# A change to a kernel

A Trainium2 kernel in raw Bass. Each change is traced through the code before it is run; then its result is given, and at the end why.

## The inputs

From the reference program:

~~~python
kernel_name = 'mk_seq_preln_d1_jaxref_r8_72e79f'
~~~

The reference program's inputs, by name, type and shape:

~~~text
L0_attn_x: float32 [2, 1024, 128]
L0_attn_W_attn: float32 [128, 384]
L0_attn_b_attn: float32 [384]
L0_attn_W_proj: float32 [128, 128]
L0_attn_b_proj: float32 [128]
L0_ffn_Wg: float32 [8, 128]
L0_ffn_W1: float32 [8, 512, 128]
L0_ffn_b1: float32 [8, 512]
L0_ffn_Wo: float32 [128, 256]
L0_ffn_bo: float32 [128]
~~~

## The kernel

This version passes the check below. Parts that the changes do not touch are left out, as marked.

~~~python
import concourse.bass as bass
from concourse import mybir
from contextlib import ExitStack
F32 = mybir.dt.float32
F32R = mybir.dt.float32r
U32 = mybir.dt.uint32
ALU = mybir.AluOpType
ACT = mybir.ActivationFunctionType
AX = mybir.AxisListType
P = 128
B, T, C = 2, 1024, 128
H, DH = 16, 8
WIN, POOLED, LEVELS = 64, 8, 4
NB = T // WIN
GH = 4
NG = H // GH
UNITS = B * NG
LK = LEVELS * POOLED
TT = T // P
SLOTS = 3
HR = GH * DH
SR = SLOTS * HR
E, HID = 8, 256
TOPK = 2
LN_EPS, GATE_EPS = 1e-5, 1e-9
QSCALE = 1.0 / float(DH) ** 0.5
PAD = WIN
C_IDENT = 0
C_BAND = C_IDENT + P
C_PADMASK = C_BAND + WIN
C_POOLW = C_PADMASK + NB * LK
C_DEN = C_POOLW + 1
C_IOTA = C_DEN + GH * DH
C_ONES = C_IOTA + E
C_SPREAD = C_ONES + P
C_ALLONE = C_SPREAD + P
C_SEL = C_ALLONE + 1
C_HEAD = C_SEL + 2
C_COLS = C_HEAD + GH
def shape_constants(np):
# ... lines 41 to 46 left out
    c[:, C_PADMASK:C_PADMASK + NB * LK] = real
    weight = POOLED * 2.0 ** ((np.arange(P) % LK) // POOLED)
    c[:, C_POOLW] = weight
    for j in range(GH):
        c[j * LK:(j + 1) * LK, C_DEN + j * DH:C_DEN + (j + 1) * DH] = weight[:LK, None]
    c[:, C_IOTA:C_IOTA + E] = np.arange(E)
    c[0:2, C_ONES:C_ONES + P] = 1.0
    c[0:H, C_SPREAD:C_SPREAD + C] = np.arange(C)[None, :] // DH == np.arange(H)[:, None]
    c[:, C_ALLONE] = 1.0
    c[0, C_SEL], c[1, C_SEL + 1] = 1.0, 1.0
    for r in range(SR + 2 * GH):
        c[r, C_HEAD + r % GH] = 1.0
    return c
GENERAL = {"bias", "xT", "qk", "kp", "v", "pv", "guard", "shiftT", "spread", "proj", "w1", "w2", "x2T", "gatelog", "hidT", "y"}
ACT_LAST = {"v", "hidT"}
ACT_FIRST = {"xT", "qk", "w1", "x2T"}
LAG = 3
GUARD_AT = [2, 0, 0, 4, 2, 0, 0]
HEADS_AT = {(u, (5 if u == NG - 1 else 6) + j): [(u + 2, j)] for u in range(UNITS - 2) if u + 2 != NG for j in range(GH)}
HEADS_AT.update({(NG - 1, 0): [(NG, 0), (NG, 1)], (NG - 1, 1): [(NG, 2), (NG, 3)]})
SPU = 2 + NB // 2
def schedule():
    s = [("stat", 0, 0), ("stat", 0, 1), ("apply", 0, 0), ("apply", 0, 1), ("weights",), ("xT", 0, 0), ("xT", 0, 1), ("bias",), ("pool", 0)]
    s += [("qk", 0, 0, 0), ("qk", 0, 0, 1), ("kp", 0), ("qk", 0, 1, 0), ("qk", 0, 1, 1), ("constants",), ("weight columns",)]
    s += [*[("heads", 0, j) for j in range(GH)], ("v", 0, 0), *[("guard", 0, m) for m in range(4)], ("shift", 0), ("shiftT", 0)]
    s += [*[("heads", 1, j) for j in range(GH)], ("v", 0, 1)]
    unmasked, local, norms = [], [], []
    def mask():
        s.append(("mask",) + unmasked.pop(0))
    def attend():
        u, k = local.pop(0)
        s.append(("out", u, k))
        if k % 4 == 1 and norms:
            s.append(norms.pop(0))
        if k % 4 == 3:
            norms.append(("norm", u, k // 4))
    beside = {
        0: {1: [("pv", 0)], 5: [("stat", 1, 0)], 7: [("apply", 1, 0), ("stat", 1, 1)], 9: [("apply", 1, 1)]},
        1: {6: [("xT", 1, 0)], 8: [("xT", 1, 1)]},
        2: {4: [("qk", 1, 0, 0)], 5: [("pool", 1)], 6: [("qk", 1, 0, 1)], 7: [("kp", 1)], 8: [("qk", 1, 1, 0)], 9: [("qk", 1, 1, 1)]},
        3: {7: [("v", 1, 0)], 8: [("v", 1, 1)]},
        4: {3: [("norm", NG - 1, 1)], 6: [("rden", 0)], 8: [("spread", 0, 0), ("spread", 0, 1)], 9: [("proj", 0, 0), ("proj", 0, 1)]},
        5: {5: [("stat2", 0, 0)], 7: [("apply2", 0, 0)]},
        6: {0: [("x2T", 0, 0)], 4: [("stat2", 0, 1)], 6: [("apply2", 0, 1), ("w2",)], 8: [("x2T", 0, 1)], 9: [("gatelog", 0, 0)]},
        7: {0: [("gatelog", 0, 1)], 1: [("gatelog", 0, 2)], 2: [("gatelog", 0, 3)],
            3: [("gate", 0, 0)], 5: [("gate", 0, 1)], 7: [("gate", 0, 2)], 9: [("gate", 0, 3)]}}
    for i in range(E):
        beside[UNITS - 1].setdefault(i + 1, []).append(("w1", i))
    for u in range(UNITS):
        for i in range(SPU):
            s.append(("score", u, i))
            if unmasked:
                mask()
            if i >= 2:
                local.append((u, i - 2))
                unmasked.append((u, i - 2))
            if len(local) > LAG:
                attend()
            s += beside.get(u, {}).get(i, [])
            s += [("heads",) + h for h in HEADS_AT.get((u, i), [])]
            if u + 1 < UNITS:
                first = GUARD_AT[u]
                if first <= i < first + 4:
                    s.append(("guard", u + 1, i - first))
                if i == first + 3:
                    s.append(("shift", u + 1))
                if i == first + 4:
                    s.append(("shiftT", u + 1))
        if u % NG == NG - 1:
            mask()
            while local:
                if len(local) == 1 and u == NG - 1:
                    s.append(("pv", 1))
                attend()
            if u == UNITS - 1:
                s += norms
            norms.clear()
    beside = {(0, 3): [("rden", 1)], (1, 6): [("spread", 1, 0)], (2, 2): [("spread", 1, 1)], (2, 7): [("proj", 1, 0)], (3, 2): [("proj", 1, 1)],
              (3, 4): [("stat2", 1, 0)], (4, 2): [("apply2", 1, 0)], (4, 3): [("stat2", 1, 1)], (4, 6): [("x2T", 1, 0)], (5, 1): [("apply2", 1, 1)],
              (5, 4): [("x2T", 1, 1)], (5, 6): [("gatelog", 1, 0)], (5, 7): [("gatelog", 1, 1)], (6, 0): [("gatelog", 1, 2)], (6, 1): [("gatelog", 1, 3)],
              (6, 2): [("gate", 1, 0)], (6, 5): [("gate", 1, 1)], (7, 1): [("gate", 1, 2)], (7, 4): [("gate", 1, 3)]}
    for t in range(B * TT):
        for e in range(E):
            s.append(("hidden", t, e))
            s += beside.get((t, e), [])
            if t and e == 5:
                s.append(("hidT", t - 1))
            if t and e == 7:
                s.append(("y", t - 1))
    return s + [("hidT", B * TT - 1), ("y", B * TT - 1)]
SCHEDULE = schedule()
GEN = [s for s in SCHEDULE if s[0] in GENERAL]
GEN_AT = {s: n for n, s in enumerate(GEN)}
GEN_BANKS = 3
SCORE_BANKS = 3
HID_BANKS = 5
P_RING = 5
SIG_RING = 3
TMP_RING = 5
STAGES = 4
LN_TILES = TT // 2
def build(nc, x_d, wattn_d, battn_d, wproj_d, bproj_d, wg_d, w1_d, b1_d, wo_d, bo_d, const_d, out_d):
    ctx = ExitStack()
    with ctx:
        def sb(name, shape, dt=F32):
            return ctx.enter_context(nc.sbuf_tensor(name, shape, dt))
        def sem(name):
            return ctx.enter_context(nc.semaphore(name))
        const = sb("const", [P, C_COLS])
        ident = const[:, C_IDENT:C_IDENT + P]
        band = const[:, C_BAND:C_BAND + WIN]
        rows2 = sb("rows2", [2, NB * LK + P], F32R)
        bv2 = sb("bv2", [2, C], F32R)
        bv_raw = sb("bv_raw", [2, C])
        bv_hi = sb("bv_hi", [2, C], F32R)
        bv_lo = sb("bv_lo", [2, C])
        xres = sb("xres", [P, B * TT, C])
        xnorm = sb("xnorm", [P, B * TT, C])
        attT = sb("attT", [P, T])
        denom = sb("denom", [P, T])
        wattn = attT[:, 0:3 * C]
# ... lines 168 to 175 left out
        bias_col = sb("bias_col", [P, 2])
        wproj = sb("wproj", [P, C])
        bproj_b = sb("bproj_b", [P, C])
        bo_b = sb("bo_b", [P, C])
        xT_hi = sb("xT_hi", [P, PAD + T], F32R)
        xT_lo = sb("xT_lo", [P, PAD + T], F32R)
        pool_sum = [sb(f"pool_sum{l}", [P, T // (POOLED << l)]) for l in range(LEVELS)]
        xpool = sb("xpool", [P, NB, LEVELS, POOLED])
# ... lines 184 to 221 left out
        wgT_lo = sb("wgT_lo", [P, E], F32R)
        x2T = [(xT_hi, xT_lo), (kst[0], kst[1])]
        glog = sb("glog", [P, TT, E])
        gtop = sb("gtop", [P, TT, 8])
        gidx = sb("gidx", [P, TT, 8], U32)
        gidx_f = sb("gidx_f", [P, TT, TOPK])
        gexp = sb("gexp", [P, TT, E])
        gsel = sb("gsel", [P, 2, TT, E])
        gsum = sb("gsum", [P, 4, TT])
        comb = sb("comb", [P, B * TT, E])
        csum = sb("csum", [P, B * TT])
        ring = [work[:, i * HID:(i + 1) * HID] for i in range(SIG_RING + TMP_RING + 4)]
        sig, gtmp = ring[0:SIG_RING], ring[SIG_RING:SIG_RING + TMP_RING]
        gacc = ring[SIG_RING + TMP_RING:SIG_RING + TMP_RING + 2]
        hidT = [r.rearrange("p (a q) -> p a q", a=2) for r in ring[SIG_RING + TMP_RING + 2:]]
        ybias = sb("ybias", [P, C])
        yout = [sb(f"yout{i}", [P, C]) for i in range(2)]
        bank = [ctx.enter_context(nc.psum_tensor(f"bank{i}", [P, 512], F32)) for i in range(8)]
        def gen_bank(step):
            return bank[5 + GEN_AT[step] % GEN_BANKS]
        x_in = [sem(f"x_in{b}") for b in range(3)]
        const_in, wattn_in, late_in = sem("const_in"), sem("wattn_in"), sem("late_in")
        w1_in = [sem(f"w1_in{i}") for i in range(STAGES)]
        cst_ready = sem("cst_ready")
        mask_done = sem("mask_done")
        xt_ready = sem("xt_ready")
        den_in, rden_ready, rden_in = sem("den_in"), sem("rden_ready"), sem("rden_in")
        zero_ready = sem("zero_ready")
        heads_ready = sem("heads_ready")
        wqkv_ready = sem("wqkv_ready")
        gen_full = sem("gen_full")
        gen_hi = sem("gen_hi")
        gen_dve = sem("gen_dve")
        gen_act = sem("gen_act")
        veps_ready, rstd_ready, xn_ready, ln2_ready = sem("veps_ready"), sem("rstd_ready"), sem("xn_ready"), sem("ln2_ready")
        nmr_ready = sem("nmr_ready")
        xb_ready = sem("xb_ready")
        pool_ready, shift_ready = sem("pool_ready"), sem("shift_ready")
        qst_in = [sem(f"qst_in{i}") for i in range(2)]
        kst_in = [sem(f"kst_in{i}") for i in range(2)]
        qmk_in = [sem(f"qmk_in{i}") for i in range(2)]
        pv_act = sem("pv_act")
        pkm_ready = sem("pkm_ready")
        shift_in = [sem(f"shift_in{i}") for i in range(2)]
        pks_in = sem("pks_in")
        score_full, exp_done, out_done, norm_done, vaug_ready = (sem(n) for n in ("score_full", "exp_done", "out_done", "norm_done", "vaug_ready"))
        w1_fixed, wg_fixed = sem("w1_fixed"), sem("wg_fixed")
        gl_ready, gsub_ready, gexp_ready, comb_ready = (sem(n) for n in ("gl_ready", "gsub_ready", "gexp_ready", "comb_ready"))
        hid_full, sig_done, hid_done, acc_done = (sem(n) for n in ("hid_full", "sig_done", "hid_done", "acc_done"))
        out_sent = [sem(f"out_sent{i}") for i in range(2)]
        dve_step, pool_step = sem("dve_step"), sem("pool_step")
        def wait_gen_done(eng, step):
            kind = step[0] in ACT_LAST
            n = sum((s[0] in ACT_LAST) == kind for s in GEN[:GEN_AT[step] + 1])
            eng.wait_ge(gen_act if kind else gen_dve, n)
        def wait_gen_full(eng, step):
            eng.wait_ge(gen_full, GEN_AT[step] + 1)
        def wait_gen_hi(eng, step):
            eng.wait_ge(gen_hi, sum(s[0] in ACT_FIRST for s in GEN[:GEN_AT[step] + 1]))
        def wait_unit_loads(eng, u, *sems):
            for pair, n in sems:
                eng.wait_ge(pair[u % 2], 16 * n * (u // 2 + 1))
        def pv_part(eng, bk, ci, j):
            src = slice(ci * LK, (ci + 1) * LK)
            out = vpool[j * LK:(j + 1) * LK, ci:NB:4, :, j * DH:(j + 1) * DH]
            val = bk[src, :].rearrange("p (c g x) -> p c g x", c=4, g=NG)[:, :, :, j * DH:(j + 1) * DH]
            weight = const[src, C_POOLW:C_POOLW + 1]
            if ci >= 2:
                return eng.activation(out, val, ACT.Copy, scale=weight)
            return eng.tensor_scalar(out, val, weight, None, ALU.mult)
        PV_PARTS = [(ci, j) for ci in range(2) for j in range(GH)]
        QST, KST, QMK, SHIFT = (qst_in, 3), (kst_in, 3), (qmk_in, 4), (shift_in, 2)
        block = ctx.enter_context(nc.Block())
        @block.sync
        def _(sp):
# ... lines 297 to 305 left out
            sp.dma_start(wg_raw[:, :], wg_d).then_inc(late_in, 16)
            def move(dst, src):
                return sp.dma_start(dst.bitcast(F32), src.bitcast(F32))
            def load_w1(n):
                sp.dma_start(w1_stage[n % STAGES], w1_d[n].rearrange("(t p) c -> p t c", p=P)).then_inc(w1_in[n % STAGES], 16)
            def load_queries(u):
                b, g, s = u // NG, u % NG, u % 2
                rows = slice(g * HR, (g + 1) * HR)
                wait_gen_done(sp, ("qk", b, 0, 1))
                if u >= 2:
                    sp.wait_ge(score_full, (u - 2) * SPU + 2)
                    wait_unit_loads(sp, u - 2, QMK)
                for n, src in enumerate((q_hi, q_hi, q_lo)):
                    move(qst[s][n * HR:(n + 1) * HR, :], src[rows, :]).then_inc(qst_in[s], 16)
            def load_pooled(u):
                b, g, s = u // NG, u % NG, u % 2
                rows = slice(g * HR, (g + 1) * HR)
                if u:
                    sp.wait_ge(pkm_ready, GH * u)
                wait_gen_done(sp, ("kp", b))
                for n, src in enumerate((kpool_hi, kpool_lo, kpool_hi)):
                    move(pks[n * HR:(n + 1) * HR, :], src[rows, :]).then_inc(pks_in, 16)
            def load_stacks(u):
                load_queries(u)
                load_pooled(u)
            def load_keys(u):
                g, s = u % NG, u % 2
                rows = slice(g * HR, (g + 1) * HR)
                wait_gen_done(sp, ("qk", u // NG, 1, 1))
                if u >= 2:
                    sp.wait_ge(score_full, (u - 1) * SPU)
                for n, src in enumerate((k_hi, k_lo, k_hi)):
                    move(kst[s][n * HR:(n + 1) * HR, PAD:], src[rows, :]).then_inc(kst_in[s], 16)
            def load_head_queries(u):
                s = u % 2
                wait_unit_loads(sp, u, QST)
                if u < 2:
                    sp.wait_ge(zero_ready, 2 * u + 2)
                for j in range(GH):
                    move(qmk[s][j:SR:GH, j, :], qst[s][j:SR:GH, :]).then_inc(qmk_in[s], 16)
            def load_local(u):
                load_keys(u)
                load_head_queries(u)
            def load_shift(u):
                s = u % 2
                wait_gen_done(sp, ("shiftT", u))
                move(qmk[s][SR:SR + 2, :, :], nshiftT[:, :]).then_inc(shift_in[s], 16)
                move(qst[s][SR:SR + 2 * GH, :], nshiftT[:, :]).then_inc(shift_in[s], 16)
            def load_denominators(b):
                sp.wait_ge(norm_done, 2 * NG * (b + 1))
                sp.dma_start(dcomp[:, :], denom[0:P:DH, :]).then_inc(den_in, 16)
            def load_reciprocals(b):
                sp.wait_ge(rden_ready, b + 1)
                sp.dma_start(rden, dcomp[:, :]).then_inc(rden_in, 16)
# ... lines 360 to 398 left out
        def _(gp):
            steps = [0]
            def then(ins):
                steps[0] += 1
                ins.then_inc(pool_step, 1)
                gp.wait_ge(pool_step, steps[0])
            then(gp.memset(nhalf[:, :], -0.5))
            def rstd_of(n):
                cols = slice(LN_TILES * (n % 2), LN_TILES * (n % 2 + 1))
                gp.wait_ge(veps_ready, n + 1)
                gp.tensor_tensor(rstd[:, cols], veps[:, cols], nhalf[:, cols], ALU.pow).then_inc(rstd_ready, 1)
                if n >= 2 * B:
                    gp.wait_ge(rstd_ready, n + 1)
                    then(gp.tensor_tensor(nmr[:, cols], mv[:, cols, 0], rstd[:, cols], ALU.mult))
                    gp.tensor_scalar(nmr[:, cols], nmr[:, cols], -1.0, None, ALU.mult).then_inc(nmr_ready, 1)
            def add_bproj(b):
                gp.wait_ge(xn_ready, 2 * (b + 1))
                gp.wait_ge(late_in, 80)
                gp.tensor_tensor(xres[:, b * TT:(b + 1) * TT, :], xres[:, b * TT:(b + 1) * TT, :],
                                 bproj_b[:, :].unsqueeze(1).broadcast_to([P, TT, C]), ALU.add).then_inc(xb_ready, 1)
# ... lines 419 to 431 left out
            def blank_keys(i):
                then(gp.memset(kst[i][:, 0:PAD].bitcast(F32), 0.0))
                gp.memset(kst[i][SR:SR + 2, :].bitcast(F32), 1.0).then_inc(zero_ready, 1)
                gp.wait_ge(zero_ready, 2 * i + 1)
            def blank_queries(i):
                gp.memset(qmk[i][:, :, :].bitcast(F32), 0.0).then_inc(zero_ready, 1)
                gp.wait_ge(zero_ready, 2 * i + 2)
# ... lines 439 to 455 left out
            def fix_w1(n):
                st = w1_stage[n % STAGES]
                wait_gen_done(gp, ("bias",))
                gp.wait_ge(w1_in[n % STAGES], 16 * (n // STAGES + 1))
                then(gp.tensor_tensor(st[:, :, 0:C - 1], st[:, :, 0:C - 1], st[:, :, C - 1:C].broadcast_to([P, 4, C - 1]), ALU.subtract))
                gp.tensor_copy(st[:, :, C - 1:C], b1_col[:, 4 * n:4 * n + 4].unsqueeze(2)).then_inc(w1_fixed, 1)
            adds = 0
            for step in SCHEDULE:
                if step[0] == "norm":
                    hu = 2 * step[1] + step[2]
                    if hu + 2 < 2 * UNITS and hu + 2 != UNITS and hu + 2 != UNITS + 1:
                        values_of(hu + 2)
                elif step[0] in ("stat", "stat2") and step[1:] != (0, 0) and step != ("stat", 0, 1) or step == ("stat2", 0, 0):
                    rstd_of(n_ln)
                    n_ln += 1
                elif step == ("apply", 1, 1):
                    add_bproj(1)
                elif step == ("v", 1, 1):
                    values_of(UNITS)
                    values_of(UNITS + 1)
                elif step == ("x2T", 0, 0):
                    gp.wait_ge(late_in, 80)
                    then(gp.tensor_tensor(wg_raw[:, 0:C - 1], wg_raw[:, 0:C - 1], wg_raw[:, C - 1:C].broadcast_to([E, C - 1]), ALU.subtract))
                    gp.memset(wg_raw[:, C - 1:C], 0.0).then_inc(wg_fixed, 1)
                elif step == ("gatelog", 0, 1):
                    for n in range(STAGES):
                        fix_w1(n)
                elif step[0] == "w1" and step[1] >= STAGES:
                    fix_w1(step[1])
                elif step[0] == "hidden" and step[2] > 0:
                    _, t, e = step
                    gp.wait_ge(hid_done, t * E + e + 1)
                    if e > 1:
                        gp.wait_ge(acc_done, adds)
                    adds += 1
                    gp.tensor_tensor(gacc[t % 2][:, :], gacc[t % 2][:, :], gtmp[(adds - 1) % TMP_RING][:, :], ALU.add).then_inc(acc_done, 1)
        @block.scalar
        def _(act):
            act.dma_start(wattn[:, :], wattn_d).then_inc(wattn_in, 16)
            act.dma_start(bias_row[:, :], battn_d.rearrange("(a n) -> a n", a=1)).then_inc(wattn_in, 16)
            act.dma_start(b1_rows, b1_d.rearrange("e (t p) -> (e t) p", p=P)).then_inc(wattn_in, 16)
            act.dma_start(bv_raw[:, :], battn_d[2 * C:3 * C].partition_broadcast(2)).then_inc(wattn_in, 16)
            act.wait_ge(const_in, 16)
            for i in range(2):
                act.activation(pkm[i][SR:SR + 2 * GH, :, :, :],
                               const[SR:SR + 2 * GH, C_HEAD:C_HEAD + GH].unsqueeze(1).unsqueeze(3).broadcast_to([2 * GH, NB, GH, LK]),
                               ACT.Copy).then_inc(heads_ready, 1)
            sc = lo = hn = 0
            for step in SCHEDULE:
                kind = step[0]
                if kind == "xT":
                    _, b, n = step
                    wait_gen_full(act, step)
                    if b:
                        wait_gen_full(act, ("pv", 0))
                    act.activation(xT_hi[:, PAD + 512 * n:PAD + 512 * (n + 1)], gen_bank(step)[:, :], ACT.Copy).then_inc(gen_hi, 1)
                elif kind == "qk":
                    _, b, t, n = step
                    wait_gen_full(act, step)
                    if b == 0:
                        wait_gen_done(act, ("bias",))
                    if b:
                        wait_unit_loads(act, NG - 1, QST, KST)
                        wait_unit_loads(act, NG - 2, QST, KST)
                    act.activation(arena[:, 2 * t, 512 * n:512 * (n + 1)], gen_bank(step)[:, :], ACT.Identity,
                                   bias=bias_col[:, t:t + 1]).then_inc(gen_hi, 1)
                elif kind == "v":
                    _, b, n = step
                    wait_gen_full(act, step)
                    if b:
                        act.wait_ge(vaug_ready, UNITS)
                    full = gen_bank(step)[:, :].rearrange("p (w c) -> p w c", w=4)
                    act.activation(vwin[:, 8 * n + 1:8 * n + 8:2, :], full, ACT.Copy)
                    act.activation(vwin[WIN:P, 8 * n:8 * n + 7:2, :], full[0:WIN], ACT.Copy)
                    k = 4 if n == 0 else 3
                    act.activation(vwin[0:WIN, 8 * n + 2:8 * n + 2 * k + 1:2, :], full[WIN:P, 0:k, :], ACT.Copy).then_inc(gen_act, 1)
                elif kind == "w1":
                    n = step[1]
                    wait_gen_full(act, step)
                    act.activation(w1T_hi[:, n, :], gen_bank(step)[:, :], ACT.Copy).then_inc(gen_hi, 1)
                elif kind == "x2T":
                    _, b, n = step
                    wait_gen_full(act, step)
                    act.activation(x2T[b][0][:, PAD + 512 * n:PAD + 512 * (n + 1)], gen_bank(step)[:, :], ACT.Copy).then_inc(gen_hi, 1)
                elif kind == "pv":
                    b = step[1]
# ... lines 542 to 578 left out
                elif kind == "norm":
# ... lines 580 to 584 left out
                    act.activation(attT[rows, cols], bank[3 + hu % 2][0:32, :], ACT.Copy)
                    act.activation(denom[rows, cols], bank[3 + hu % 2][32:64, :], ACT.Copy).then_inc(norm_done, 1)
                elif kind == "gate" and step[2] == 0:
                    act.wait_ge(gsub_ready, step[1] + 1)
                    act.activation(gexp[:, :, :], gexp[:, :, :], ACT.Exp).then_inc(gexp_ready, 1)
                elif kind == "hidden":
# ... lines 591 to 593 left out
                    if hn >= SIG_RING:
                        act.wait_ge(hid_done, hn - SIG_RING + 1)
                    act.activation(sig[hn % SIG_RING][:, :], bank[hn % HID_BANKS][:, HID:2 * HID], ACT.Sigmoid).then_inc(sig_done, 1)
                    hn += 1
# ... lines 598 to 605 left out
        def _(dve):
            steps = [0]
            def then(ins):
                steps[0] += 1
                ins.then_inc(dve_step, 1)
                dve.wait_ge(dve_step, steps[0])
# ... lines 612 to 626 left out
            def normalise(tiles):
                o = LN_TILES * (lns[1] % 2)
                lns[1] += 1
                dve.wait_ge(rstd_ready, lns[1])
                for i, t in enumerate(tiles):
                    ins = dve.tensor_scalar(xnorm[:, t, :], xres[:, t, :], mv[:, o + i, 0:1], rstd[:, o + i:o + i + 1], ALU.subtract, ALU.mult)
                return ins
            def tiles_of(b, n):
                return range(b * TT + 4 * n, b * TT + 4 * n + 4)
            lns = [0, 0]
            def by_d(ap):
                return ap.rearrange("p (g j d) -> p g d j", g=NG, j=GH)
            def by_row(ap):
                return ap.rearrange("p (g d j) -> p g d j", g=NG, j=GH)
            def weights():
                dve.wait_ge(wattn_in, 64)
                dve.tensor_scalar(by_row(bias_perm[:, 0:C]), by_d(bias_row[:, 0:C]), QSCALE, None, ALU.mult)
                dve.tensor_copy(by_row(bias_perm[:, C:2 * C]), by_d(bias_row[:, C:2 * C]))
                dve.tensor_scalar(by_row(wqkv[:, 0:C]), by_d(wattn[:, 0:C]), QSCALE, None, ALU.mult)
                dve.tensor_copy(by_row(wqkv[:, C:2 * C]), by_d(wattn[:, C:2 * C]))
                then(dve.tensor_copy(wqkv[:, 2 * C:3 * C], wattn[:, 2 * C:3 * C]))
                then(dve.tensor_copy(wqkv_hi[:, :], wqkv[:, :]))
                dve.tensor_tensor(wqkv_lo[:, :], wqkv[:, :], wqkv_hi[:, :].bitcast(F32), ALU.subtract).then_inc(wqkv_ready, 1)
            def constants():
                dve.wait_ge(const_in, 16)
                dve.tensor_copy(rows2[:, 0:NB * LK], const[0:2, C_PADMASK:C_PADMASK + NB * LK])
                dve.tensor_copy(rows2[:, NB * LK:NB * LK + P], const[0:2, C_ONES:C_ONES + P])
                then(dve.tensor_copy(bv_hi[:, :], bv_raw[:, :]))
                then(dve.tensor_tensor(bv_lo[:, :], bv_raw[:, :], bv_hi[:, :].bitcast(F32), ALU.subtract))
                then(dve.tensor_scalar(bv_lo[:, :], bv_lo[:, :], const[0:2, C_SEL + 1:C_SEL + 2], None, ALU.mult))
                dve.scalar_tensor_tensor(bv2[:, :], bv_hi[:, :].bitcast(F32), const[0:2, C_SEL:C_SEL + 1], bv_lo[:, :], ALU.mult, ALU.add)\
                   .then_inc(cst_ready, 1)
            def weight_columns():
                then(dve.tensor_copy(vpool[:, :, :, 32:64].rearrange("p c g d -> p (c g) d"),
                                     const[:, C_DEN:C_DEN + 32].unsqueeze(1).broadcast_to([P, NB * NG, 32])))
            def gate(b, part):
                tiles = slice(b * TT, (b + 1) * TT)
                if part == 0:
                    wait_gen_done(dve, ("gatelog", b, 3))
                    for t in range(TT):
                        ins = dve.max(gtop[:, t, :], glog[:, t, :])
                    then(ins)
                    dve.tensor_tensor(gexp[:, :, :], glog[:, :, :], gtop[:, :, 0:1].broadcast_to([P, TT, E]), ALU.subtract).then_inc(gsub_ready, 1)
                if part == 1:
                    for t in range(TT):
# ... lines 672 to 685 left out
                if part == 3:
# ... lines 687 to 690 left out
                    then(dve.tensor_reduce(csum[:, tiles], comb[:, tiles, :], AX.X, ALU.add))
            dve.memset(xT_hi[:, 0:PAD].bitcast(F32), 0.0)
            dve.memset(xT_lo[:, 0:PAD].bitcast(F32), 0.0)
            dve.memset(vpool[:, :, :, 0:32].rearrange("p c g d -> p (c g) d"), 0.0)
            then(dve.memset(xpool[:, :, :, :], 0.0))
            hn = lo = 0
            for step in SCHEDULE:
                kind = step[0]
                if kind in GENERAL and kind not in ACT_LAST:
                    bk = gen_bank(step)
                    (wait_gen_hi if kind in ACT_FIRST else wait_gen_full)(dve, step)
                if kind == "bias":
                    dve.tensor_copy(bias_col[:, :], bk[:, 0:2])
                    dve.tensor_copy(b1_col[:, :], bk[:, P:P + 4 * E]).then_inc(gen_dve, 1)
                elif kind == "weights":
                    weights()
                elif kind == "constants":
                    constants()
                elif kind == "weight columns":
                    weight_columns()
                elif kind == "stat":
                    _, b, n = step
                    dve.wait_ge(x_in[n if b == 0 else 2], 16)
                    statistics(tiles_of(b, n))
                elif kind == "apply":
                    normalise(tiles_of(*step[1:])).then_inc(xn_ready, 1)
                elif kind == "xT":
                    _, b, n = step
                    if b:
                        dve.wait_ge(pool_ready, b)
                    cols = slice(PAD + 512 * n, PAD + 512 * (n + 1))
                    dve.tensor_tensor(xT_lo[:, cols], bk[:, :], xT_hi[:, cols].bitcast(F32), ALU.subtract).then_inc(xt_ready, 1)
                    dve.tensor_reduce(pool_sum[0][:, 64 * n:64 * (n + 1)], bk[:, :].rearrange("p (a k) -> p a k", k=POOLED), AX.X, ALU.add)\
                       .then_inc(gen_dve, 1)
                elif kind == "pool":
                    wait_gen_done(dve, ("xT", step[1], 1))
                    for l in range(1, LEVELS):
                        pair = pool_sum[l - 1][:, :].rearrange("p (a two) -> p a two", two=2)
                        then(dve.tensor_tensor(pool_sum[l][:, :], pair[:, :, 0], pair[:, :, 1], ALU.add))
                    for l in range(LEVELS):
                        rep = 1 << l
                        n = NB // rep - 1
                        ins = dve.tensor_scalar(xpool[:, rep:NB, l, :].rearrange("p (a r) k -> p a r k", r=rep),
                                                pool_sum[l][:, 0:n * POOLED].rearrange("p (a k) -> p a k", k=POOLED)
                                                .unsqueeze(2).broadcast_to([P, n, rep, POOLED]),
                                                1.0 / (POOLED * rep), None, ALU.mult)
                    then(ins)
                    then(dve.tensor_copy(xpool_hi[:, :, :], xpool[:, :, :, :].rearrange("p c l k -> p c (l k)")))
                    dve.tensor_tensor(xpool_lo[:, :, :], xpool[:, :, :, :].rearrange("p c l k -> p c (l k)"),
                                      xpool_hi[:, :, :].bitcast(F32), ALU.subtract).then_inc(pool_ready, 1)
                elif kind == "qk":
                    _, b, t, n = step
                    cols = slice(512 * n, 512 * (n + 1))
                    dve.scalar_tensor_tensor(arena[:, 2 * t + 1, cols], bk[:, :], bias_col[:, t:t + 1],
                                             arena[:, 2 * t, cols].bitcast(F32), ALU.add, ALU.subtract).then_inc(gen_dve, 1)
                elif kind == "kp":
                    b = step[1]
                    if b:
# ... lines 749 to 751 left out
                    then(dve.tensor_copy(kpool_hi[:, :], kpool[:, :]))
                    dve.tensor_tensor(kpool_lo[:, :], kpool[:, :], kpool_hi[:, :].bitcast(F32), ALU.subtract).then_inc(gen_dve, 1)
                elif kind == "pv":
                    b = step[1]
# ... lines 756 to 759 left out
                    dve.wait_ge(pv_act, b + 1)
                    pv_part(dve, bk, *PV_PARTS[-1]).then_inc(gen_dve, 1)
                elif kind == "guard":
                    _, u, m = step
                    if u and m == 0:
                        dve.wait_ge(shift_ready, u)
                    sc = bk[:, :].rearrange("p (i c j l k) -> p i c j l k", i=2, c=2, l=LEVELS, k=POOLED)
# ... lines 767 to 770 left out
                    dve.tensor_reduce(mx[0:WIN, :, :], sc[0:WIN, :, 0, :, 0, :], AX.X, ALU.max)
                    dve.tensor_reduce(mx[WIN:P, :, :], sc[WIN:P, :, 1, :, 0, :], AX.X, ALU.max).then_inc(gen_dve, 1)
                elif kind == "shift":
                    u = step[1]
# ... lines 775 to 781 left out
                elif kind == "shiftT":
                    u = step[1]
                    if u:
                        wait_unit_loads(dve, u - 1, SHIFT)
                    dve.tensor_copy(nshiftT[:, :], bk[0:2 * GH * TT, 0:P]).then_inc(gen_dve, 1)
                elif kind == "mask":
                    _, u, k = step
# ... lines 789 to 796 left out
                elif kind == "spread":
                    _, b, h = step
                    cols = slice(512 * h, 512 * (h + 1))
                    dve.wait_ge(norm_done, 2 * NG * (b + 1))
                    dve.tensor_tensor(attT[:, cols], attT[:, cols], bk[:, :], ALU.mult).then_inc(gen_dve, 1)
                elif kind == "proj":
                    _, b, n = step
                    tiles = slice(b * TT + 4 * n, b * TT + 4 * n + 4)
                    dve.wait_ge(xb_ready, b + 1)
                    dve.tensor_tensor(xres[:, tiles, :], xres[:, tiles, :], bk[:, :].rearrange("p (t c) -> p t c", t=4), ALU.add)\
                       .then_inc(gen_dve, 1)
                elif kind == "stat2":
                    _, b, n = step
                    wait_gen_done(dve, ("proj", b, n))
                    statistics(tiles_of(b, n))
                elif kind == "w1":
                    dve.tensor_tensor(w1T_lo[:, step[1], :], bk[:, :], w1T_hi[:, step[1], :].bitcast(F32), ALU.subtract).then_inc(gen_dve, 1)
                elif kind == "w2":
                    dve.tensor_copy(woT[:, :, :], bk[:, 0:HID].rearrange("p (a c) -> p a c", a=2))
                    then(dve.tensor_copy(wgT[:, :], bk[:, HID:HID + E]))
                    then(dve.tensor_copy(wgT_hi[:, :], wgT[:, :]))
                    dve.tensor_tensor(wgT_lo[:, :], wgT[:, :], wgT_hi[:, :].bitcast(F32), ALU.subtract).then_inc(gen_dve, 1)
                elif kind == "x2T":
                    _, b, n = step
                    cols = slice(PAD + 512 * n, PAD + 512 * (n + 1))
                    dve.tensor_tensor(x2T[b][1][:, cols], bk[:, :], x2T[b][0][:, cols].bitcast(F32), ALU.subtract).then_inc(gen_dve, 1)
                elif kind == "gatelog":
                    n = step[2]
                    dve.tensor_copy(glog[:, 2 * n:2 * n + 2, :], bk[:, 2 * n * E:(2 * n + 2) * E].rearrange("p (t e) -> p t e", e=E)).then_inc(gen_dve, 1)
                elif kind == "gate":
                    gate(*step[1:])
                elif kind == "hidden":
# ... lines 829 to 834 left out
                    else:
                        m = t * (E - 1) + e - 1
                        if m >= TMP_RING:
                            dve.wait_ge(acc_done, m - TMP_RING + 1)
                        dst = gtmp[m % TMP_RING]
                    dve.scalar_tensor_tensor(dst[:, :], bank[hn % HID_BANKS][:, 0:HID], comb[:, t, e:e + 1], sig[hn % SIG_RING][:, :],
                                             ALU.mult, ALU.mult).then_inc(hid_done, 1)
                    hn += 1
                elif kind == "y":
# ... lines 844 to 848 left out
                    then(dve.scalar_tensor_tensor(ybias[:, :], bo_b[:, :], csum[:, t:t + 1], xres[:, t, :], ALU.mult, ALU.add))
                    dve.tensor_tensor(yout[t % 2][:, :], ybias[:, :], bk[:, 0:C], ALU.add).then_inc(gen_dve, 1)
        @block.tensor
        def _(pe):
            def split3(out, lhs, rhs, start=True, stop=True):
                pe.matmul(out, lhs[0], rhs[0], start=start, stop=False)
                pe.matmul(out, lhs[0], rhs[1], start=False, stop=False)
                return pe.matmul(out, lhs[1], rhs[0], start=False, stop=stop)
            wq, wk, wv = (tuple(w[:, t * C:(t + 1) * C] for w in (wqkv_hi, wqkv_lo)) for t in range(3))
            sc = lo = hn = 0
            for step in SCHEDULE:
                kind = step[0]
                if kind in GENERAL:
                    bk = gen_bank(step)
                    n = GEN_AT[step]
                    if n >= GEN_BANKS:
                        wait_gen_done(pe, GEN[n - GEN_BANKS])
                if kind == "bias":
                    pe.wait_ge(wqkv_ready, 1)
                    for t in range(2):
                        ins = pe.matmul(bk[:, t:t + 1], bias_perm[0:1, t * C:(t + 1) * C], const[0:1, C_ONES:C_ONES + 1], start=True, stop=True)
                    ins = pe.transpose(bk[:, P:P + 4 * E], b1_rows, ident[0:4 * E, 0:4 * E])
                elif kind == "xT":
                    _, b, n = step
                    pe.wait_ge(xn_ready, 2 * b + n + 1)
                    if b == n == 0:
                        pe.wait_ge(const_in, 16)
                    for i in range(4):
                        ins = pe.transpose(bk[:, i * P:(i + 1) * P], xnorm[:, b * TT + 4 * n + i, :], ident)
                elif kind == "qk":
                    _, b, t, n = step
                    pe.wait_ge(xt_ready, 2 * b + n + 1)
                    cols = slice(PAD + 512 * n, PAD + 512 * (n + 1))
                    ins = split3(bk[:, :], (wq, wk)[t], (xT_hi[:, cols], xT_lo[:, cols]))
                elif kind == "kp":
                    pe.wait_ge(pool_ready, step[1] + 1)
                    ins = split3(bk[:, :], wk, tuple(x[:, :, :].rearrange("p c k -> p (c k)") for x in (xpool_hi, xpool_lo)))
                elif kind == "v":
                    _, b, n = step
                    pe.wait_ge(cst_ready, 1)
                    pe.wait_ge(xt_ready, 2 * b + n + 1)
                    for i in range(4):
                        t = 4 * n + i
                        rows = slice(PAD + t * P, PAD + (t + 1) * P)
                        out = bk[:, i * C:(i + 1) * C]
                        split3(out, (xT_hi[:, rows], xT_lo[:, rows]), wv, stop=False)
                        ins = pe.matmul(out, rows2[:, NB * LK:NB * LK + P], bv2[:, :], start=False, stop=True)
                elif kind == "pv":
                    pe.wait_ge(cst_ready, 1)
                    for i in range(4):
                        out = bk[:, i * C:(i + 1) * C]
                        split3(out, tuple(x[:, 4 * i:4 * i + 4, :].rearrange("p c k -> p (c k)") for x in (xpool_hi, xpool_lo)), wv, stop=False)
                        ins = pe.matmul(out, rows2[:, 4 * i * LK:4 * (i + 1) * LK], bv2[:, :], start=False, stop=True)
                elif kind == "guard":
                    _, u, m = step
                    wait_unit_loads(pe, u, QST)
                    pe.wait_ge(pkm_ready, GH * (u + 1))
                    for i in range(2):
                        t = 2 * m + i
                        ins = pe.matmul(bk[:, i * 256:(i + 1) * 256], qst[u % 2][0:SR, t * P:(t + 1) * P],
                                        pkm[u % 2][0:SR, 2 * t:2 * t + 2, :, :].rearrange("p c j k -> p (c j k)"), start=True, stop=True)
                elif kind == "shiftT":
                    pe.wait_ge(shift_ready, step[1] + 1)
                    ins = pe.transpose(bk[0:2 * GH * TT, 0:P], nshift_parts[:, :, :, :].bitcast(F32).rearrange("p n j i -> p (n j i)"), ident)
                elif kind == "spread":
                    _, b, n = step
# ... lines 915 to 923 left out
                elif kind == "w1":
# ... lines 925 to 928 left out
                    for i in range(4):
                        ins = pe.transpose(bk[:, i * P:(i + 1) * P], w1_stage[step[1] % STAGES][:, i, :], ident)
                elif kind == "w2":
                    pe.wait_ge(wg_fixed, 1)
                    for i in range(2):
                        pe.transpose(bk[:, i * P:(i + 1) * P], wo_raw[:, i * P:(i + 1) * P], ident)
                    ins = pe.transpose(bk[:, HID:HID + E], wg_raw[:, :], ident[0:E, 0:E])
                elif kind == "x2T":
                    _, b, n = step
                    pe.wait_ge(ln2_ready, 2 * b + n + 1)
                    for i in range(4):
                        ins = pe.transpose(bk[:, i * P:(i + 1) * P], xnorm[:, b * TT + 4 * n + i, :], ident)
                elif kind == "gatelog":
                    _, b, n = step
                    wait_gen_done(pe, ("x2T", b, 1))
                    wait_gen_done(pe, ("w2",))
                    for t in (2 * n, 2 * n + 1):
                        rows = slice(PAD + t * P, PAD + (t + 1) * P)
                        ins = split3(bk[:, t * E:(t + 1) * E], tuple(x[:, rows] for x in x2T[b]), (wgT_hi[:, :], wgT_lo[:, :]))
                elif kind == "hidT":
                    t = step[1]
                    pe.wait_ge(acc_done, (E - 1) * (t + 1))
                    for i in range(2):
                        ins = pe.transpose(bk[:, i * P:(i + 1) * P], gacc[t % 2][:, i * P:(i + 1) * P], ident)
                elif kind == "y":
                    t = step[1]
                    wait_gen_done(pe, ("hidT", t))
                    for i in range(2):
                        ins = pe.matmul(bk[:, 0:C], hidT[t % 2][:, i, :], woT[:, i, :], start=(i == 0), stop=(i == 1))
                elif kind == "score":
                    _, u, i = step
                    s = u % 2
                    out = bank[sc % SCORE_BANKS]
                    if sc >= SCORE_BANKS:
                        pe.wait_ge(exp_done, sc - SCORE_BANKS + 1)
                    if i == 0:
                        pe.wait_ge(heads_ready, min(u, 1) + 1)
                        wait_unit_loads(pe, u, SHIFT)
                    if i < 2:
                        for k in range(8):
                            c = 8 * i + k
                            ins = pe.matmul(out[:, k * WIN:(k + 1) * WIN], pkm[s][0:SR + 2 * GH, c, :, :].rearrange("p j k -> p (j k)"),
                                            qst[s][0:SR + 2 * GH, c * WIN:(c + 1) * WIN], start=True, stop=True)
                    else:
                        if i == 2:
                            wait_unit_loads(pe, u, KST, QMK)
# ... lines 975 to 980 left out
                elif kind == "out":
# ... lines 982 to 985 left out
                    if k % 4 == 0:
                        pe.wait_ge(vaug_ready, hu + 1)
                        if hu >= 2:
                            pe.wait_ge(norm_done, hu - 1)
                    if k == 0 and u % NG == 0:
                        wait_gen_done(pe, ("pv", u // NG))
                    for i in range(2):
                        c = 2 * k + i
                        o = ob[0:64, (c % 8) * WIN:(c % 8 + 1) * WIN]
                        for j in range(GH):
                            pe.matmul(o, vaug[hu % 2][:, c % 8, j, :], prob[lo % P_RING][:, i, j, :], start=(j == 0), stop=False)
                        ins = pe.matmul(o, vpool[:, c, u % NG, :], probp[u % 2][:, c, :], start=False, stop=True)
                    ins.then_inc(out_done, 1)
                    lo += 1
                elif kind == "hidden":
                    _, t, e = step
                    b = t // TT
                    if hn >= HID_BANKS:
                        pe.wait_ge(hid_done, hn - HID_BANKS + 1)
                    elif hn == 0:
                        pe.wait_ge(exp_done, UNITS * SPU)
# ... lines 1007 to 1018 left out
_INS = ["L0_attn_x", "L0_attn_W_attn", "L0_attn_b_attn", "L0_attn_W_proj", "L0_attn_b_proj", "L0_ffn_Wg", "L0_ffn_W1",
        "L0_ffn_b1", "L0_ffn_Wo", "L0_ffn_bo"]
def kernel(**inputs):
# ... lines 1022 to 1026 left out
    for name in _INS:
        a = np.ascontiguousarray(inputs[name])
        arrays[name] = a
        args.append(nc.dram_tensor(name, a.shape, mybir.dt.from_np(a.dtype), kind="ExternalInput").ap())
    arrays["shape_constants"] = shape_constants(np)
    args.append(nc.dram_tensor("shape_constants", (P, C_COLS), F32, kind="ExternalInput").ap())
    args.append(nc.dram_tensor("out", (B, T, C), F32, kind="ExternalOutput").ap())
# ... lines 1034 to 1037 left out
~~~

## The check

Each version is built for the chip and then run in the instruction-level simulator with its race detector on. The run must end, and the outputs must be finite and agree with the reference within bounds. A version can fail by a data race, a semaphore race, a deadlock, NaN or inf, wrong values, a read of memory that it has not written, or a refusal by the build. The simulator fills memory that was never written with NaN and refuses most reads of bytes that still belong to an earlier tile.

## Change 1, to the kernel above

~~~diff
--- before.py
+++ after.py
@@ -66,8 +66,8 @@
 HEADS_AT.update({(NG - 1, 0): [(NG, 0), (NG, 1)], (NG - 1, 1): [(NG, 2), (NG, 3)]})
 SPU = 2 + NB // 2
 def schedule():
-    s = [("stat", 0, 0), ("stat", 0, 1), ("apply", 0, 0), ("apply", 0, 1), ("weights",), ("xT", 0, 0), ("xT", 0, 1), ("bias",), ("pool", 0)]
-    s += [("qk", 0, 0, 0), ("qk", 0, 0, 1), ("kp", 0), ("qk", 0, 1, 0), ("qk", 0, 1, 1), ("constants",), ("weight columns",)]
+    s = [("stat", 0, 0), ("stat", 0, 1), ("apply", 0, 0), ("apply", 0, 1), ("xT", 0, 0), ("xT", 0, 1), ("weights",), ("pool", 0)]
+    s += [("xlo", 0, 0), ("xlo", 0, 1), ("bias",), ("kp", 0), ("qk", 0, 0, 0), ("qk", 0, 0, 1), ("qk", 0, 1, 0), ("qk", 0, 1, 1), ("constants",), ("weight columns",)]
     s += [*[("heads", 0, j) for j in range(GH)], ("v", 0, 0), *[("guard", 0, m) for m in range(4)], ("shift", 0), ("shiftT", 0)]
     s += [*[("heads", 1, j) for j in range(GH)], ("v", 0, 1)]
     unmasked, local, norms = [], [], []
@@ -82,7 +82,7 @@
             norms.append(("norm", u, k // 4))
     beside = {
         0: {1: [("pv", 0)], 5: [("stat", 1, 0)], 7: [("apply", 1, 0), ("stat", 1, 1)], 9: [("apply", 1, 1)]},
-        1: {6: [("xT", 1, 0)], 8: [("xT", 1, 1)]},
+        1: {6: [("xT", 1, 0), ("xlo", 1, 0)], 8: [("xT", 1, 1), ("xlo", 1, 1)]},
         2: {4: [("qk", 1, 0, 0)], 5: [("pool", 1)], 6: [("qk", 1, 0, 1)], 7: [("kp", 1)], 8: [("qk", 1, 1, 0)], 9: [("qk", 1, 1, 1)]},
         3: {7: [("v", 1, 0)], 8: [("v", 1, 1)]},
         4: {3: [("norm", NG - 1, 1)], 6: [("rden", 0)], 8: [("spread", 0, 0), ("spread", 0, 1)], 9: [("proj", 0, 0), ("proj", 0, 1)]},
@@ -244,7 +244,7 @@
         w1_in = [sem(f"w1_in{i}") for i in range(STAGES)]
         cst_ready = sem("cst_ready")
         mask_done = sem("mask_done")
-        xt_ready = sem("xt_ready")
+        sum_ready = sem("sum_ready")
         den_in, rden_ready, rden_in = sem("den_in"), sem("rden_ready"), sem("rden_in")
         zero_ready = sem("zero_ready")
         heads_ready = sem("heads_ready")
@@ -719,11 +719,14 @@
                     if b:
                         dve.wait_ge(pool_ready, b)
                     cols = slice(PAD + 512 * n, PAD + 512 * (n + 1))
-                    dve.tensor_tensor(xT_lo[:, cols], bk[:, :], xT_hi[:, cols].bitcast(F32), ALU.subtract).then_inc(xt_ready, 1)
                     dve.tensor_reduce(pool_sum[0][:, 64 * n:64 * (n + 1)], bk[:, :].rearrange("p (a k) -> p a k", k=POOLED), AX.X, ALU.add)\
-                       .then_inc(gen_dve, 1)
+                       .then_inc(sum_ready, 1)
+                elif kind == "xlo":
+                    _, b, n = step
+                    cols = slice(PAD + 512 * n, PAD + 512 * (n + 1))
+                    dve.tensor_tensor(xT_lo[:, cols], gen_bank(("xT", b, n))[:, :], xT_hi[:, cols].bitcast(F32), ALU.subtract).then_inc(gen_dve, 1)
                 elif kind == "pool":
-                    wait_gen_done(dve, ("xT", step[1], 1))
+                    dve.wait_ge(sum_ready, 2 * step[1] + 2)
                     for l in range(1, LEVELS):
                         pair = pool_sum[l - 1][:, :].rearrange("p (a two) -> p a two", two=2)
                         then(dve.tensor_tensor(pool_sum[l][:, :], pair[:, :, 0], pair[:, :, 1], ALU.add))
@@ -877,7 +880,7 @@
                         ins = pe.transpose(bk[:, i * P:(i + 1) * P], xnorm[:, b * TT + 4 * n + i, :], ident)
                 elif kind == "qk":
                     _, b, t, n = step
-                    pe.wait_ge(xt_ready, 2 * b + n + 1)
+                    wait_gen_done(pe, ("xT", b, n))
                     cols = slice(PAD + 512 * n, PAD + 512 * (n + 1))
                     ins = split3(bk[:, :], (wq, wk)[t], (xT_hi[:, cols], xT_lo[:, cols]))
                 elif kind == "kp":
@@ -886,7 +889,7 @@
                 elif kind == "v":
                     _, b, n = step
                     pe.wait_ge(cst_ready, 1)
-                    pe.wait_ge(xt_ready, 2 * b + n + 1)
+                    wait_gen_done(pe, ("xT", b, n))
                     for i in range(4):
                         t = 4 * n + i
                         rows = slice(PAD + t * P, PAD + (t + 1) * P)
~~~

### Trace

1. The diff, hunk by hunk.
 - schedule head: "weights" moves behind both xT steps, a new step "xlo" appears, "bias" follows xlo, and "kp" moves ahead of all four qk steps.
 - beside[1]: each xT of batch 1 is followed by its xlo.
 - Semaphores: `xt_ready` goes, `sum_ready` comes.
 - DVE xT: only the reduce into `pool_sum[0]` remains, raising `sum_ready`. "xlo" writes `xT_lo` from the xT bank and raises `gen_dve`. "pool" waits on `sum_ready`.
 - PE qk and v: the wait on `xt_ready` becomes `wait_gen_done(pe, ("xT", b, n))`.

2. General ring, first trips. "xlo" is not in GENERAL, so it takes no bank. GEN starts xT00, xT01, bias, kp, qk000, qk001, qk010, qk011, on banks 5, 6, 7, 5, 6, 7, 5, 6. None of these is in ACT_LAST, so the `gen_dve` targets are 1 to 8 in that order. DVE raises at xlo00 (1), xlo01 (2), bias (3), kp (4), then the qk steps. Do the counts still name the right steps? Yes: the xlo pair precedes bias. In batch 1 each xlo directly follows its xT in the same list, so no other `gen_dve` step falls between. Counts agree.

3. Are bank reads protected until reuse? kp is GEN index 3 on bank 5; PE waits for GEN[0], `gen_dve` 1, raised by xlo00. The reduce of bank 5 precedes it on DVE, and for batch 0 `dve.wait_ge(sum_ready, 2)` in pool stands between. In batch 1 reduce and xlo are adjacent reads of one bank, and the raise sits on the later one. The Trainium skill calls the VectorE queue strict FIFO and describes a held-back start after the pipe drains. The two write different buffers, so only the PE overwrite depends on that order; this closes as a read in front of a raise on the same strict FIFO.

4. Does xlo read `xT_hi` before ACT has written it? The xT branch on DVE runs `wait_gen_hi` for the same step, since xT is in ACT_FIRST, and xlo comes later on that engine. For xT00 the target is 1, for xT01 it is 2. kp is not in ACT_FIRST, so moving it leaves `gen_hi` order alone. For batch 1, ACT waits `wait_gen_full(act, ("pv", 0))` before `xT_hi` is overwritten, and DVE follows that through `gen_hi`; the xlo write to `xT_lo` is therefore behind the PE reads of v and qk that precede pv 0. Closed.

5. `sum_ready`: raises at xT00, xT01, xT10, xT11 give 1 to 4. Pool 0 waits for 2, pool 1 for 4. The batch 1 reduce waits `pool_ready` 1 before replacing `pool_sum[0]`. Closed.

6. Deadlock? DVE: reduce, reduce, weights, pool 0, xlo, xlo, bias, kp. PE: xT00, xT01, bias (waits `wqkv_ready`, raised in weights), kp (waits `pool_ready` 1 and `gen_dve` 1), qk000 (`gen_dve` 2). ACT: xT00, xT01, then qk000, which waits bias at `gen_dve` 3. No wait points backwards. PE reads of `wqkv_hi` in kp follow the `wqkv_ready` wait in bias. Closed.

7. PE qk and v: the wait on xT count 1 or 2 is met by xlo, whose raise covers `xT_lo`; `xT_hi` precedes it through `gen_hi`. Batch 1 likewise. No printed line uses `xt_ready` any more; lines left out cannot be checked.

8. Now the moved kp on DVE. Its order used to be bias, qk000, qk001, kp. What did those qk steps bring? ACT at qk with b == 0 runs `wait_gen_done(act, ("bias",))`, then raises `gen_hi`; DVE's qk waits `gen_hi`. So before the old kp, DVE had waited, through ACT, on completion of its own `dve.tensor_copy(bias_col[:, :], bk[:, 0:2])`.

9. In the new order bias and kp are neighbours on DVE. kp's only printed wait for b = 0 is `wait_gen_full`, value 4. PE reaches 4 after transposes, the bias matmuls and the kp matmul; its waits on the way are `wqkv_ready` 1, `pool_ready` 1 and `gen_dve` 1. None needs `gen_dve` 3. So nothing printed orders the `bias_col` write with what kp reads next.

10. Does kp read `bias_col`? The lines that form `kpool` from the bank are left out. Printed evidence is strong, though: the kp matmul is `split3` with `wk` alone and adds no bias row, unlike v and pv, which add `rows2` times `bv2`. Local keys get `bias_col[:, 1:2]` in qk. Pooled keys need the same bias to match, and the next printed line splits `kpool` directly. The padmask columns are also filled on all 128 partitions, while `rows2` takes only two. So the bias has to enter at the left-out lines, most naturally as a [P, 1] operand from `bias_col`.

11. Is program order on DVE enough? The Trainium skill says the drain does not make a same-engine read after write safe, and measured a [P, 1] per-partition scalar read stale without a semaphore. It also says one intervening DVE op removed the staleness on silicon, and the b1_col copy stands between here. That is a timing fact, not an order: this kernel wraps such pairs in `then(...)`, as with `kpool_hi` after `kpool`. A detector that asks for a semaphore would report the pair. A wait in the left-out lines would close it, but the old order gave no cause for one.

12. Other moved readers: DVE qk still gets the bias order through `gen_hi`. Const data reaches kp after PE's `const_in` wait at xT00 and the chain through `gen_full`. Batch 1 kp is far behind bias, with qk steps in between. Nothing more is found.

13. Weighing: counts, banks and deadlock close. The one open access is kp's read of `bias_col` for batch 0, which lost the qk waits that ordered it. It would be met early and on every schedule as a missing order, while values likely come out right. The forecast is a data race on `bias_col`, with the uncertainty resting on the unprinted kp lines.

Verdict before the run: it fails with a data race (chance of passing: 33 in 100).

### Result

The version failed with a data race.

~~~text
RaceCondition: Single-core race (core 0)
READ(bias_col) without proper synchronization with prior op WRITE(bias_col) which is DVE instruction #51, but this READ is only synchronized with DVE instructions through #49.
Prior Instruction I-1834 : DVE TensorCopy wait:S[gen_full]>=3 out=[dt.float32@bias_col_set:[[2, 128], [1, 2]]] in=[dt.float32@bank7_set:[[512, 128], [1, 2]]] 
Current Instruction I-1837 : DVE TensorScalarPtr wait:S[gen_full]>=4 out=[dt.float32@kpool_set:[[512, 128], [1, 512]]] in=[dt.float32@bank5_set:[[512, 128], [1, 512]], dt.float32@bias_col_set+1:[[2, 128], [1, 1]], dt.float32@const_set+192:[[1008, 128], [1, 512]]] op0=AluOpType.add reverse0=False op1=AluOpType.mult reverse1=False apply_transpose=False is_tensor_scalar_addr=False is_scalar_tensor_tensor=True is_tensor_tensor_scan=False negate_second_output=False  update:S[dve_step]++1
~~~

## Trying a fix

Step 10 inferred the operand and step 9 the missing order. The message confirms both: I-1837 reads `bias_col_set+1` on `gen_full` >= 4, after I-1834 (#51) wrote `bias_col`. The reach through #49 fits xlo00, `gen_dve` 1, on which PE's kp waits. The repair must make DVE await the bias step before this read.

~~~diff
--- before.py
+++ after.py
@@ -749,4 +749,5 @@
                 elif kind == "kp":
                     b = step[1]
+                    wait_gen_done(dve, ("bias",))
                     if b:
                         dve.wait_ge(pks_in, 48 * NG)
~~~

The wait asks for `gen_dve` 3, raised by the `b1_col` copy that follows the `bias_col` write, so the read gets the completion that ACT's qk already relies on. Both copies precede kp on DVE and need only `gen_full` 3, so no deadlock arises; later raises come after the wait. No count changes. The printed qk readers keep their order. The remaining risk is a second missing order in left-out lines, which seems small. Chance of passing: 87 in 100.

The patched version passed the check.

The run confirms that kp's new wait on the bias count closes the missing order and that no second fault was hidden behind it; the patched version was not run on a chip. This cures the fault and keeps every part of the change. It gives up only the unwaited issue of kp behind bias. The wait also covers the `b1_col` copy, and in batch 1 it is already met. The printed lines also offer another place to mend: `then(...)` around the `bias_col` copy in DVE's bias branch would order the write before kp (not run).

## Why change 1 failed

The deciding rule comes from the message: program order on DVE does not order a read after a write. The Trainium skill agrees and measured a [P, 1] scalar read stale, but also that one intervening DVE op removes the staleness. Here the `b1_col` copy intervenes, so harm on a chip is unclear (not run).

Before the change several paths gave the order, and the trace found only the one through ACT and `gen_hi`. A second was pool 0, which stood between bias and the qk steps. Its `then(...)` lines made DVE wait on `dve_step` raises of instructions issued after the bias copy, and such a wait covers the earlier copy too, since the message counts coverage "through" an instruction. The new schedule moved pool 0 ahead of bias, and so took this path away together with the qk steps.

A third path was the bank ring. The old kp was GEN index 5, on the bank of bias, index 2, so PE waited for bias (`gen_dve` 3) before its kp matmul, and DVE's kp follows that through `gen_full`. The new kp is index 3 and waits only for GEN[0], `gen_dve` 1.

The trace in hindsight. The forecast was right, by the true cause. Steps 8 to 10 decided it: the lost `gen_hi` chain and kp's read of `bias_col`. Step 10 inferred that read from left-out lines; the message confirms it, with `const` as a further operand. Step 9's wait value and its `gen_dve` bound of 1 recount correctly, though its list of PE's waits leaves out `xn_ready` and `const_in`, neither of which gives the order, and step 2's banks agree with the message. Step 8's old order is incomplete: pool 0 stood between bias and the qk steps, and its `then(...)` waits already ordered the `bias_col` write, so moving pool ahead of bias was part of the loss; step 13 names only the qk waits. Both steps also miss that PE's bank wait for kp fell from bias to xT00. Step 3 leaned on the strict FIFO for two reads of one bank; the patched version passed with that shape, as the kernel did before the change in bias, where two copies read one bank and only the later raises `gen_dve`. Step 11's doubt about a hidden wait is settled: there was none. Its remark that a wait would close the pair is borne out by the patched version. Step 13's guess that values likely come out right stays untested on silicon.

To carry over. When steps are reordered on one engine, list the waits, cross-engine and same-engine, that the steps formerly in between supplied, and those that a step's old place in the bank ring supplied, and check that each same-engine read after write, [P, 1] scalar operands included, still has a semaphore path or an explicit drain.
